# A change to a kernel

A Trainium2 kernel in Tile for eight cores. Each change is traced through the code before it is run; then its result is given, and at the end why.

## The inputs

From the reference program:

~~~python
kernel_name = 'mk_flamingo_gated_d1_seqx_r2_a8a510'
~~~

The reference program's inputs, by name, type and shape, before any split over the cores:

~~~text
x: bfloat16 [2, 2048, 512]
ctx_1024: bfloat16 [2, 154, 512]
g_xattn: bfloat16 [1]
g_ffn: bfloat16 [1]
L0_ffn_gate_w: bfloat16 [8, 512]
L0_ffn_expert_w: bfloat16 [8, 512, 512]
~~~

## The kernel

This version passes the check below. Lines that stand in the diff are not repeated here, as marked.

~~~python
# ... lines 1 to 3 stand in the diff
from concourse import mybir
A = mybir.AluOpType
AF = mybir.ActivationFunctionType
# ... lines 7 to 52 stand in the diff
    K = constants()
    bfc = lambda a: a.astype(ml_dtypes.bfloat16)
    d_ident = nc.inline_tensor(K["ident"], name="c_ident")
# ... lines 56 to 65 stand in the diff
        pT = es.enter_context(tc.psum_pool(name="pT", bufs=2))
        pD = es.enter_context(tc.psum_pool(name="pD", bufs=3))
# ... lines 68 to 216 stand in the diff
        L0 = late.enter_context(tc.sbuf_pool(name="late", bufs=1))
        WTs = []
        wv = ins["L0_ffn_expert_w"].rearrange("(z e) d c -> z (e d) c", z=2)
        def load_w(z):
            WT = L0.tile([128, 4, 2048], BF, name="WT")
            for k in range(4):
                nc.sync.dma_start_transpose(WT[:, k, :], wv[z, :, k * 128:(k + 1) * 128])
            return WT
# ... lines 225 to 234 stand in the diff
        for b in range(4):
            pt = pT.tile([128, 4, 128], BF, name="ptq", tag="t")
            for k in range(4):
                nc.tensor.transpose(pt[:, k, :], xq[:, b, k * 128:(k + 1) * 128], identb[:])
            nc.scalar.copy(xqT[:, :, b * 128:(b + 1) * 128], pt[:])
        gT = P.tile([128, 4, 8], BF, name="gT")
        pg = pT.tile([128, 4, 8], BF, name="pg", tag="t")
        for k in range(4):
            nc.tensor.transpose(pg[:, k, :], gw[:, k * 128:(k + 1) * 128], identb[0:8, 0:8])
        nc.scalar.copy(gT[:], pg[:])
        mhalf = P.tile([128, 1], F32, name="mhalf")
        nc.gpsimd.memset(mhalf[:], -0.5)
        onesb = P.tile([128, 128], BF, name="onesb")
        nc.gpsimd.memset(onesb[:], 1.0)
        psg = pT.tile([128, 8], F32, name="psg", tag="t")
        for k in range(4):
# ... lines 251 to 256 stand in the diff
            for k in range(4):
# ... lines 258 to 264 stand in the diff
        nc.gpsimd.tensor_copy(tscale[0:76, :], th[0:76, 0:1])
        for b, nr, c0 in blocks:
            ts = th[0:nr, 0:1] if b == 0 else tscale[0:nr, :]
            pc = pT.tile([nr, 8], F32, name="pc", tag="t")
            for k in range(4):
                nc.tensor.matmul(pc[:], ctxTa[:, k, c0:c0 + nr], gT[:, k, :], start=(k == 0), stop=(k == 3))
            cg = P.tile([nr, 8], F32, name=f"cgf{b}")
# ... lines 272 to 400 stand in the diff
            nc.scalar.activation(ex[:], lg[:], AF.Exp, bias=nb[:], scale=rs[:])
            mx = TL.tile([128, 8], F32, name="mx")
            den = TL.tile([128, 1], F32, name="den")
            nc.vector.scalar_tensor_tensor(mx[:], lg[:], top[:, 1:2], ex[:], A.is_ge, A.mult, accum_out=den[:])
            rd = TL.tile([128, 1], F32, name="rd")
# ... lines 406 to 428 stand in the diff
            for b in range(4):
                cc.wait_inc(cc.sems[b], 16, acquire=[every[:, b]])
        for b in range(4):
            for n in range(2):
                ov = outs[0][n].rearrange("(q b p) c -> b p q c", q=4, p=128)
                nc.sync.dma_start(out=ov[b], in_=every[:, b, 4 * n:4 * n + 4, :])
~~~

## The check

Each version is built for the chip and then run in the instruction-level simulator with its race detector on. The run must end, and the outputs must be finite and agree with the reference within bounds. A version can fail by a data race, a semaphore race, a deadlock, NaN or inf, wrong values, a read of memory that it has not written, or a refusal by the build. The simulator fills memory that was never written with NaN and refuses most reads of bytes that still belong to an earlier tile. Tile gives a tile its slot at its first write; tiles of one tag take their slots in the order in which the code first writes them, while other ready work may be reordered; a deadlock over slots is found when the kernel is built.

## Change 1, to the kernel above

~~~diff
--- before.py
+++ after.py
@@ -1,3 +1,4 @@
+import contextlib
 import numpy as np
 import ml_dtypes
 import concourse.bass as bass
@@ -7,46 +8,43 @@
 AX = mybir.AxisListType
 F32 = mybir.dt.float32
 BF = mybir.dt.bfloat16
-ET = mybir.EngineType
 BIG = 1e30
 R, T, C = 154, 2048, 512
-S = 218
-NG, FL = 7, 32
-GF0 = [0, 31, 62, 93, 124, 155, 186]
+NCH, W = 32, 64
+S = R + NCH - 1
+NU = 9
+NG, FL = 14, 14
+GF0 = [round(g * (S - FL) / (NG - 1)) for g in range(NG)]
+RP = 160
 EPS = 1e-5
+PERM = np.concatenate([np.r_[0:39], np.r_[115:154], np.r_[39:115]])
 def input_shard_spec():
     return {"x": ("core_a", None, None), "ctx_1024": ("core_a", None, None)}
-def lane_f(c):
-    return c + 32 * (c >= 32)
-def sigma(c):
-    return c + (c >= 32)
 def constants():
     k = {}
     k["ident"] = np.eye(128, dtype=np.float32)
-    sel = np.zeros((4, 128, 2, NG, 128), np.float32)
+    sel = np.zeros((4, 128, NG, 128), np.float32)
     rowi = np.zeros((4, 128, FL), np.float32)
     for q in range(4):
         for g in range(NG):
-            for u in range(17):
-                c = 16 * q + u - 1
-                m = 17 * g + u
+            for u in range(NU):
+                c = 8 * q + u - 1
+                m = NU * g + u
                 if c < 0:
                     rowi[q, m, :] = -1.0
                     continue
-                sel[q, lane_f(c), 0, g, m] = 1.0
-                sel[q, 127 - lane_f(c), 1, g, m] = 1.0
-                rowi[q, m, :] = GF0[g] + np.arange(FL) - sigma(c)
-    k["sel"] = sel.reshape(4, 128, 2 * NG * 128)
+                sel[q, 64 + c, g, m] = 1.0
+                sel[q, 32 + (NCH - 1 - c), g, m] = 1.0
+                rowi[q, m, :] = GF0[g] + np.arange(FL) - c
+    k["sel"] = sel.reshape(4, 128, NG * 128)
     k["rowi"] = rowi
-    kill = np.zeros((128, 2), np.float32)
-    kill[[0, 32, 64, 96], 0] = BIG
-    kill[:, 1] = BIG
-    kill[[0, 32], 1] = 0.0
+    kill = np.zeros((64, 1), np.float32)
+    kill[[0, 32], 0] = BIG
     k["kill"] = kill
-    ones = np.zeros((24, 128), np.float32)
-    ones[[3, 7, 11], :] = 1.0
+    ones = np.zeros((4, 128), np.float32)
+    ones[3, :] = 1.0
     k["onesel"] = ones
-    k["iota"] = np.broadcast_to(np.concatenate([np.r_[0:39], np.r_[115:154], np.r_[39:115]]).astype(np.float32), (128, R)).copy()
+    k["iota"] = np.broadcast_to(PERM.astype(np.float32), (128, R)).copy()
     return k
 def kernel(tc, ins, outs):
     nc = tc.nc
@@ -56,10 +54,9 @@
     d_sel = nc.inline_tensor(K["sel"], name="c_sel")
     d_rowi = nc.inline_tensor(K["rowi"], name="c_rowi")
     d_kill = nc.inline_tensor(K["kill"], name="c_kill")
-    d_ones = nc.inline_tensor(bfc(K["onesel"]), name="c_ones")
+    d_ones = nc.inline_tensor(K["onesel"], name="c_ones")
     d_identb = nc.inline_tensor(bfc(K["ident"]), name="c_identb")
     d_iota = nc.inline_tensor(K["iota"], name="c_iota")
-    import contextlib
     es = contextlib.ExitStack()
     with es:
         P = es.enter_context(tc.sbuf_pool(name="main", bufs=1))
@@ -68,149 +65,166 @@
         pH = es.enter_context(tc.psum_pool(name="pH", bufs=1))
         early = contextlib.ExitStack()
         E0 = early.enter_context(tc.sbuf_pool(name="early", bufs=1))
+        wave = contextlib.ExitStack()
+        WV = wave.enter_context(tc.sbuf_pool(name="wave", bufs=1, side="right"))
         x = ins["x"][0]
         ctx = ins["ctx_1024"][0]
         pid = nc.sync.partition_id()
         q = pid % 4
+        ORDER = (0, 3, 1, 2)
+        xn, xT = {}, {}
+        xv = x.rearrange("(n t p) c -> n p t c", p=128, t=4)
+        def load_nat(n):
+            xn[n] = E0.tile([128, 4, C], BF, name=f"xn{n}")
+            for z in range(2):
+                nc.sync.dma_start(out=xn[n][:, 2 * z:2 * z + 2, :], in_=xv[n][:, 2 * z:2 * z + 2, :])
+        def load_tr(n):
+            xT[n] = E0.tile([128, 4, 512], BF, name=f"xT{n}")
+            for k in range(4):
+                nc.sync.dma_start_transpose(xT[n][:, k, :], x[n * 512:(n + 1) * 512, k * 128:(k + 1) * 128])
+        identb = P.tile([128, 128], BF, name="identb")
+        nc.scalar.dma_start(out=identb[:], in_=d_identb[:])
         cx = [P.tile([78, C], BF, name="cx0"), P.tile([76, C], BF, name="cx1")]
         nc.scalar.dma_start(out=cx[0][0:39, :], in_=ctx[0:39, :])
         nc.scalar.dma_start(out=cx[0][39:78, :], in_=ctx[115:154, :])
+        load_nat(0)
+        load_nat(3)
         nc.scalar.dma_start(out=cx[1][:], in_=ctx[39:115, :])
-        identb = P.tile([128, 128], BF, name="identb")
-        nc.scalar.dma_start(out=identb[:], in_=d_identb[:])
-        xn = E0.tile([128, 16, C], BF, name="xn")
-        xv = x.rearrange("(t p) c -> p t c", p=128)
-        for i in range(4):
-            nc.sync.dma_start(out=xn[:, 4 * i:4 * i + 4, :], in_=xv[:, 4 * i:4 * i + 4, :])
-        xT = E0.tile([128, 4, T], BF, name="xT")
-        for k in range(4):
-            nc.sync.dma_start_transpose(xT[:, k, :], x[:, k * 128:(k + 1) * 128])
-        onesel = P.tile([24, 128], BF, name="onesel")
-        nc.scalar.dma_start(out=onesel[:], in_=d_ones[:])
         ident = P.tile([128, 128], F32, name="ident")
         nc.scalar.dma_start(out=ident[:], in_=d_ident[:])
-        kill = P.tile([128, 2], F32, name="kill")
+        onesel = P.tile([4, 128], F32, name="onesel")
+        nc.scalar.dma_start(out=onesel[:], in_=d_ones[:])
+        kill = P.tile([64, 1], F32, name="kill")
         nc.scalar.dma_start(out=kill[:], in_=d_kill[:])
-        iota = P.tile([128, R], F32, name="iota")
-        nc.scalar.dma_start(out=iota[:], in_=d_iota[:])
-        dD = nc.dram_tensor("dD", [2, 282, T], F32)
-        big = E0.tile([128, T], F32, name="big")
+        load_tr(0)
+        load_tr(3)
+        load_nat(1)
+        load_nat(2)
+        load_tr(1)
+        load_tr(2)
+        dD = nc.dram_tensor("dD", [2, 4, 170, 512], F32)
+        dDv = dD[:].rearrange("h n r c -> (h n) r c")
+        big = E0.tile([8, 512], F32, name="big")
         nc.gpsimd.memset(big[:], BIG)
-        for h in range(2):
-            nc.gpsimd.dma_start(out=dD[h, 0:64, :], in_=big[0:64, :])
-            nc.gpsimd.dma_start(out=dD[h, 218:282, :], in_=big[64:128, :])
+        for r0 in (0, 162):
+            nc.gpsimd.dma_start(out=dDv[:, r0:r0 + 8, :].rearrange("a r c -> r a c"),
+                                in_=big[:].unsqueeze(1).to_broadcast([8, 8, 512]))
+        DR = WV.tile([128, S + 1, W + 1], F32, name="DR")
+        Dk, rt = DR[0:64], DR[64:128]
+        NB = 4
+        mt = [P.tile([64, W + 1], F32, name=f"mt{i}") for i in range(NB)]
+        nc.gpsimd.memset(Dk[:, 0:24, :], BIG)
+        nc.gpsimd.memset(Dk[:, 161:S, :], BIG)
+        nc.gpsimd.tensor_copy(Dk[:, 0:S, 0:1], kill[:].unsqueeze(2).to_broadcast([64, S, 1]))
+        nc.gpsimd.memset(mt[0][:], BIG)
+        nc.gpsimd.memset(mt[0][0:1, 1:2], 0.0)
+        nc.gpsimd.memset(mt[0][32:33, 1:2], 0.0)
+        nc.gpsimd.memset(rt[:, 0, :], BIG)
         ctxTa = P.tile([128, 4, R + 1], BF, name="ctxTa")
-        nc.vector.memset(ctxTa[:, :, R:R + 1], 1.0)
+        nc.gpsimd.memset(ctxTa[:, :, R:R + 1], 1.0)
         ctxTd = P.tile([128, 4, R], BF, name="ctxTd")
-        augA = P.tile([24, R], BF, name="augA")
-        augD = P.tile([24, R], BF, name="augD")
-        for b, nr, c0 in ((0, 78, 0), (1, 76, 78)):
+        augA = P.tile([4, R], F32, name="augA")
+        augD = P.tile([4, R], F32, name="augD")
+        def context(b, nr, c0):
             pt = pT.tile([128, 4, 128], BF, name="pt", tag="t")
             for k in range(4):
                 nc.tensor.transpose(pt[:, k, 0:nr], cx[b][:, k * 128:(k + 1) * 128], identb[0:nr, 0:nr])
             nc.scalar.copy(ctxTa[:, :, c0:c0 + nr], pt[:, :, 0:nr])
-            nc.vector.tensor_copy(ctxTd[:, :, c0:c0 + nr], pt[:, :, 0:nr][:, :, ::-1])
+            nc.scalar.copy(ctxTd[:, :, c0:c0 + nr], pt[:, :, 0:nr][:, :, ::-1])
             Qc = E0.tile([78, 4], F32, name="Qc")
             sq = E0.tile([78, C], BF, name="sq")
             nc.vector.memset(Qc[:], 0.0)
             nc.vector.memset(Qc[:, 1:2], 1.0)
             nc.scalar.activation(sq[0:nr, :], cx[b][:], AF.Square, accum_out=Qc[0:nr, 0:1])
-            nc.vector.tensor_reduce(Qc[0:nr, 2:3], cx[b][:], AX.X, A.add)
-            cv = E0.tile([78, 24], BF, name="cv")
-            r1 = E0.tile([78, 4], F32, name="r1")
-            r2 = E0.tile([78, 4], F32, name="r2")
-            nc.vector.tensor_copy(cv[:, 0:4], Qc[:])
-            nc.vector.tensor_tensor(r1[:], Qc[:], cv[:, 0:4], A.subtract)
-            nc.vector.tensor_copy(cv[:, 12:16], r1[:])
-            nc.vector.tensor_tensor(r2[:], r1[:], cv[:, 12:16], A.subtract)
-            nc.vector.tensor_copy(cv[:, 20:24], r2[:])
-            nc.vector.tensor_copy(cv[:, 4:8], cv[:, 0:4])
-            nc.vector.tensor_copy(cv[:, 8:12], cv[:, 0:4])
-            nc.vector.tensor_copy(cv[:, 16:20], cv[:, 12:16])
-            pa = pT.tile([24, 128], BF, name="pa", tag="t")
-            nc.tensor.transpose(pa[:, 0:nr], cv[0:nr, :], identb[0:nr, 0:nr])
+            nc.scalar.activation(sq[0:nr, :], cx[b][:], AF.Copy, accum_out=Qc[0:nr, 2:3])
+            pa = pT.tile([4, 128], F32, name="pa", tag="t")
+            nc.tensor.transpose(pa[:, 0:nr], Qc[0:nr, :], ident[0:nr, 0:nr])
             nc.scalar.copy(augA[:, c0:c0 + nr], pa[:, 0:nr])
-            nc.vector.tensor_copy(augD[:, c0:c0 + nr], pa[:, 0:nr][:, ::-1])
-        st = E0.tile([128, 16, 6], F32, name="st")
-        for t in range(16):
-            nc.vector.bn_stats(st[:, t, :], xn[:, t, :])
-        Q = P.tile([128, 16, 4], F32, name="Q")
-        w = [P.tile([128, 16], F32, name=f"w{i}") for i in range(5)]
-        me, mo = st[:, :, 1], st[:, :, 4]
-        nc.vector.tensor_tensor(w[0][:], me, mo, A.add)
-        nc.vector.tensor_tensor(w[1][:], me, mo, A.subtract)
-        nc.vector.tensor_tensor(w[2][:], st[:, :, 2], st[:, :, 5], A.add)
-        nc.vector.scalar_tensor_tensor(w[1][:], w[1][:], 0.25, w[1][:], A.mult, A.mult)
-        nc.vector.scalar_tensor_tensor(w[2][:], w[2][:], 1.0 / C, w[1][:], A.mult, A.add)
-        ve = P.tile([128, 16], F32, name="ve")
-        nc.vector.tensor_scalar(ve[:], w[2][:], EPS, None, A.add)
-        nc.scalar.activation(w[4][:], ve[:], AF.Sqrt)
-        nc.vector.reciprocal(w[3][:], w[4][:])
-        nc.vector.tensor_scalar(Q[:, :, 2], w[0][:], -0.5, None, A.mult)
-        nc.vector.tensor_scalar(Q[:, :, 3], w[3][:], -2.0, None, A.mult)
-        nc.vector.tensor_scalar(Q[:, :, 0], w[4][:], -0.5, None, A.mult)
-        nc.vector.scalar_tensor_tensor(Q[:, :, 1], w[2][:], -256.0, w[3][:], A.mult, A.mult)
-        V = E0.tile([128, 16, 24], BF, name="V")
-        e1 = P.tile([128, 16, 4], F32, name="e1")
-        e2 = P.tile([128, 16, 4], F32, name="e2")
-        nc.vector.tensor_copy(V[:, :, 0:4], Q[:])
-        nc.vector.tensor_tensor(e1[:], Q[:], V[:, :, 0:4], A.subtract)
-        nc.vector.tensor_copy(V[:, :, 4:8], e1[:])
-        nc.vector.tensor_tensor(e2[:], e1[:], V[:, :, 4:8], A.subtract)
-        nc.vector.tensor_copy(V[:, :, 8:12], e2[:])
-        nc.gpsimd.tensor_copy(V[:, :, 12:20], V[:, :, 0:8])
-        nc.gpsimd.tensor_copy(V[:, :, 20:24], V[:, :, 0:4])
-        taug = E0.tile([24, T], BF, name="taug")
+            nc.scalar.copy(augD[:, c0:c0 + nr], pa[:, 0:nr][:, ::-1])
+        BL = ((0, 78, 0), (1, 76, 78))
+        context(*BL[0])
+        taug, R2 = {}, {}
+        def stats(ns):
+            st = E0.tile([128, 8, 6], F32, name="st")
+            for i, n in enumerate(ns):
+                for t in range(4):
+                    nc.vector.bn_stats(st[:, 4 * i + t, :], xn[n][:, t, :])
+            Q = E0.tile([128, 8, 4], F32, name="Q")
+            w = [E0.tile([128, 8], F32, name=f"w{i}") for i in range(5)]
+            me, mo = st[:, :, 1], st[:, :, 4]
+            nc.vector.tensor_tensor(w[1][:], me, mo, A.subtract)
+            nc.vector.tensor_tensor(w[2][:], st[:, :, 2], st[:, :, 5], A.add)
+            nc.vector.tensor_tensor(w[0][:], me, mo, A.add)
+            nc.vector.scalar_tensor_tensor(w[1][:], w[1][:], 0.25, w[1][:], A.mult, A.mult)
+            nc.vector.tensor_scalar(w[2][:], w[2][:], 1.0 / C, EPS, A.mult, A.add)
+            nc.vector.tensor_scalar(Q[:, :, 2], w[0][:], -0.5, None, A.mult)
+            nc.vector.tensor_tensor(w[2][:], w[2][:], w[1][:], A.add)
+            nc.scalar.activation(w[4][:], w[2][:], AF.Sqrt)
+            nc.vector.tensor_scalar(w[1][:], w[2][:], -EPS, -256.0, A.add, A.mult)
+            nc.vector.reciprocal(w[3][:], w[4][:])
+            nc.vector.tensor_scalar(Q[:, :, 0], w[4][:], -0.5, None, A.mult)
+            nc.vector.tensor_scalar(Q[:, :, 3], w[3][:], -2.0, None, A.mult)
+            nc.vector.tensor_tensor(Q[:, :, 1], w[1][:], w[3][:], A.mult)
+            for i, n in enumerate(ns):
+                pv = pT.tile([4, 512], F32, name="pv", tag="t")
+                for t in range(4):
+                    nc.tensor.transpose(pv[:, t * 128:(t + 1) * 128], Q[:, 4 * i + t, :], ident[:])
+                taug[n] = E0.tile([4, 512], F32, name=f"taug{n}")
+                (nc.vector.tensor_copy if i else nc.scalar.copy)(taug[n][:], pv[:])
+            for n in ns:
+                pr = pD.tile([78, 512], F32, name="pr", tag="d")
+                nc.tensor.matmul(pr[:], onesel[:, 0:78], taug[n][:], start=True, stop=True)
+                R2[n] = E0.tile([78, 512], F32, name=f"R2{n}")
+                nc.scalar.copy(R2[n][:], pr[:])
+        def dist(b, h, n, vec):
+            _, nr, c0 = BL[b]
+            cT, au = (ctxTd, augD) if h == 0 else (ctxTa, augA)
+            m = n if h == 0 else 3 - n
+            rv = (lambda ap: ap) if h == 0 else (lambda ap: ap[:, ::-1])
+            pd = pD.tile([78, 512], F32, name="pd", tag="d")
+            for k in range(4):
+                nc.tensor.matmul(pd[0:nr, :], cT[:, k, c0:c0 + nr], rv(xT[m][:, k, :]), start=(k == 0), stop=False)
+            nc.tensor.matmul(pd[0:nr, :], au[:, c0:c0 + nr], rv(taug[m][:]), start=False, stop=True)
+            dq = E0.tile([78, 512], F32, name="dq", bufs=4)
+            if vec:
+                nc.vector.scalar_tensor_tensor(dq[0:nr, :], pd[0:nr, :], 0.0, rv(R2[m][0:nr, :]), A.min, A.mult)
+            else:
+                dn = E0.tile([78, 512], F32, name="dn", bufs=2)
+                nc.scalar.activation(dn[0:nr, :], pd[0:nr, :], AF.Relu, scale=-1.0)
+                nc.gpsimd.tensor_tensor(dq[0:nr, :], dn[0:nr, :], rv(R2[m][0:nr, :]), A.mult)
+            de = E0.tile([78, 512], F32, name="de", bufs=4)
+            nc.scalar.activation(de[0:nr, :], dq[0:nr, :], AF.Sqrt, scale=1.0 if vec else -1.0)
+            if b == 0:
+                first, second = (39, 0) if h == 0 else (39, 0)
+                nc.sync.dma_start(out=dD[h, n, 123:162, :], in_=de[39:78, :])
+                nc.sync.dma_start(out=dD[h, n, 8:47, :], in_=de[0:39, :])
+            else:
+                nc.sync.dma_start(out=dD[h, n, 47:123, :], in_=de[0:76, :])
+        def fetch(h, n, a, b):
+            off = ((h * 4 + n) * 170 + 161 - a) * 512
+            src = bass.AP(dD, off, [[512 + W, 8], [-512, b - a], [1, W]])
+            l0 = 32 * h + 8 * n
+            nc.sync.dma_start(out=Dk[l0:l0 + 8, 8 * n + a:8 * n + b, 1:W + 1], in_=src)
+        stats((0, 3))
         for h in range(2):
-            pv = pT.tile([24, 8, 128], BF, name="pv", tag="t")
-            for t in range(8):
-                nc.tensor.transpose(pv[:, t, :], V[:, 8 * h + t, :], identb[:])
-            nc.scalar.copy(taug[:, h * 1024:(h + 1) * 1024], pv[:].rearrange("p a b -> p (a b)"))
-        R2 = E0.tile([128, T], F32, name="R2")
+            dist(0, h, 0, True)
+            fetch(h, 0, 0, 39)
+        stats((1, 2))
+        for n in (1, 2, 3):
+            for h in range(2):
+                dist(0, h, n, n == 1)
+                fetch(h, n, 0, 39)
+        context(*BL[1])
         for n in range(4):
-            pr = pD.tile([128, 512], F32, name="pr", tag="d")
-            nc.tensor.matmul(pr[:], onesel[:], taug[:, n * 512:(n + 1) * 512], start=True, stop=True)
-            nc.scalar.copy(R2[:, n * 512:(n + 1) * 512], pr[:])
-        for b, nr, c0 in ((0, 78, 0), (1, 76, 78)):
             for h in range(2):
-                cT, au = (ctxTd, augD) if h == 0 else (ctxTa, augA)
-                dq = E0.tile([78, T], F32, name="dq", bufs=2)
-                for n in range(4):
-                    pd = pD.tile([78, 512], F32, name="pd", tag="d")
-                    sl = slice(n * 512, (n + 1) * 512)
-                    rv = (lambda ap: ap[:, sl]) if h == 0 else (lambda ap: ap[:, ::-1][:, sl])
-                    for k in range(4):
-                        nc.tensor.matmul(pd[0:nr, :], cT[:, k, c0:c0 + nr], rv(xT[:, k, :]), start=(k == 0), stop=False)
-                    nc.tensor.matmul(pd[0:nr, :], au[:, c0:c0 + nr], rv(taug[:]), start=False, stop=True)
-                    nc.vector.scalar_tensor_tensor(dq[0:nr, sl], pd[0:nr, :], 0.0, rv(R2[0:nr, :]), A.min, A.mult)
-                    nc.scalar.activation(dq[0:nr, sl], dq[0:nr, sl], AF.Sqrt)
-                if b == 0:
-                    nc.sync.dma_start(out=dD[h, 64:103, :], in_=dq[0:39, :])
-                    nc.sync.dma_start(out=dD[h, 179:218, :], in_=dq[39:78, :])
-                else:
-                    nc.sync.dma_start(out=dD[h, 103:179, :], in_=dq[0:76, :])
-        wave = contextlib.ExitStack()
-        WV = wave.enter_context(tc.sbuf_pool(name="wave", bufs=1, side="right"))
-        Dk = WV.tile([128, S, 34], F32, name="Dk")
-        rt = WV.tile([128, S + 1, 34], F32, name="rt")
-        nt = WV.tile([128, S, 32], F32, name="nt")
-        NB = 6
-        mt = [P.tile([128, 34], F32, name=f"mt{i}") for i in range(NB)]
-        nc.gpsimd.tensor_copy(Dk[:, :, 0:2], kill[:, 0:1].unsqueeze(2).to_broadcast([128, S, 2]))
-        nc.gpsimd.memset(Dk[:, :, 1:2], 0.0)
-        for i in range(NB):
-            nc.gpsimd.memset(mt[i][:], BIG)
-        nc.gpsimd.memset(mt[0][0:1, 2:3], 0.0)
-        nc.gpsimd.memset(mt[0][32:33, 2:3], 0.0)
-        nc.gpsimd.memset(rt[:, 0, :], BIG)
-        pieces = [(0, 12), (12, 39), (39, 70), (70, 110), (110, 164), (164, S)]
-        for (a, b) in pieces:
+                dist(1, h, n, False)
+                fetch(h, n, 39, 77)
+        for n in range(4):
             for h in range(2):
-                for z in range(2):
-                    off = (217 - a + 33 * z) * T + 32 * z * 32 + h * 282 * T
-                    src = bass.AP(dD, off, [[T + 32, 32], [-T, b - a], [1, 32]])
-                    l0 = 64 * z + 32 * h
-                    nc.sync.dma_start(out=Dk[l0:l0 + 32, a:b, 2:34], in_=src)
+                fetch(h, n, 77, 115)
+        for n in range(4):
+            for h in range(2):
+                fetch(h, n, 115, 161)
         early.close()
         X0 = es.enter_context(tc.sbuf_pool(name="products", bufs=1))
         late = contextlib.ExitStack()
@@ -225,10 +239,10 @@
         xq = P.tile([128, 4, C], BF, name="xq")
         nc.sync.dma_start(out=xq[:], in_=x.rearrange("(q b p) c -> q p b c", q=4, p=128)[bass.ds(q, 1)].rearrange("o p b c -> (o p) b c"))
         gw = P.tile([8, C], BF, name="gw")
-        nc.sync.dma_start(out=gw[:], in_=ins["L0_ffn_gate_w"][:])
+        nc.gpsimd.dma_start(out=gw[:], in_=ins["L0_ffn_gate_w"][:])
         g2 = P.tile([128, 2], BF, name="g2")
-        nc.sync.dma_start(out=g2[:, 0:1], in_=ins["g_xattn"][:].unsqueeze(0).to_broadcast([128, 1]))
-        nc.sync.dma_start(out=g2[:, 1:2], in_=ins["g_ffn"][:].unsqueeze(0).to_broadcast([128, 1]))
+        nc.gpsimd.dma_start(out=g2[:, 0:1], in_=ins["g_xattn"][:].unsqueeze(0).to_broadcast([128, 1]))
+        nc.gpsimd.dma_start(out=g2[:, 1:2], in_=ins["g_ffn"][:].unsqueeze(0).to_broadcast([128, 1]))
         th = P.tile([128, 2], F32, name="th")
         nc.scalar.activation(th[:], g2[:], AF.Tanh)
         xqT = P.tile([128, 4, 512], BF, name="xqT")
@@ -251,6 +265,8 @@
             nc.tensor.matmul(psg[:], onesb[:], gT[:, k, :], start=(k == 0), stop=(k == 3))
         SG = P.tile([128, 8], F32, name="SG")
         nc.scalar.copy(SG[:], psg[:])
+        iota = P.tile([128, R], F32, name="iota")
+        nc.gpsimd.dma_start(out=iota[:], in_=d_iota[:])
         XG = P.tile([128, 4, 8], F32, name="XG")
         px = pT.tile([128, 4, 8], F32, name="px", tag="t")
         for b in range(4):
@@ -258,7 +274,10 @@
                 nc.tensor.matmul(px[:, b, :], xqT[:, k, b * 128:(b + 1) * 128], gT[:, k, :], start=(k == 0), stop=(k == 3))
         nc.scalar.copy(XG[:], px[:])
         blocks = ((0, 78, 0), (1, 77, 78))
-        CW = [X0.tile([nr, 8, 512], BF, name=f"CW{b}") for b, nr, _ in blocks]
+        CWd = nc.dram_tensor("CWd", [8, RP, C], BF)
+        zero = L0.tile([RP - R - 1, 8, C], BF, name="zero")
+        nc.gpsimd.memset(zero[:], 0.0)
+        nc.gpsimd.dma_start(out=CWd[:, R + 1:RP, :].rearrange("e i c -> i e c"), in_=zero[:])
         CG = [P.tile([nr, 16], BF, name=f"CG{b}") for b, nr, _ in blocks]
         tscale = P.tile([128, 1], F32, name="tscale")
         nc.gpsimd.memset(tscale[64:128, :], 1.0)
@@ -272,129 +291,148 @@
             nc.scalar.mul(cg[:], pc[:], ts)
             nc.gpsimd.tensor_copy(CG[b][:, 0:8], cg[:])
             nc.gpsimd.tensor_tensor(CG[b][:, 8:16], cg[:], CG[b][:, 0:8], A.subtract)
+        CWp = X0.tile([128, 10, 512], BF, name="CWp")
         XW = X0.tile([128, 4, 8, 512], BF, name="XW")
         for z in range(2):
             WT = load_w(z)
             for b, nr, c0 in blocks:
                 ts = th[0:nr, 0:1] if b == 0 else tscale[0:nr, :]
+                cwt = L0.tile([nr, 4, 512], BF, name=f"cwt{b}")
                 for e in range(4):
                     pw = pD.tile([nr, 512], F32, name="pw", tag="d")
                     for k in range(4):
                         nc.tensor.matmul(pw[:], ctxTa[:, k, c0:c0 + nr], WT[:, k, e * 512:(e + 1) * 512], start=(k == 0), stop=(k == 3))
-                    nc.scalar.mul(CW[b][:, 4 * z + e, :], pw[:], ts)
+                    nc.scalar.mul(cwt[:, e, :], pw[:], ts)
+                nc.gpsimd.dma_start(out=CWd[4 * z:4 * z + 4, c0:c0 + nr, :].rearrange("e i c -> i e c"), in_=cwt[:])
             for b in range(4):
                 for e in range(4):
                     pw = pD.tile([128, 512], F32, name="pw", tag="d")
                     for k in range(4):
                         nc.tensor.matmul(pw[:], xqT[:, k, b * 128:(b + 1) * 128], WT[:, k, e * 512:(e + 1) * 512], start=(k == 0), stop=(k == 3))
                     nc.scalar.copy(XW[:, b, 4 * z + e, :], pw[:])
+        for e in range(8):
+            nc.gpsimd.dma_start(out=CWp[16 * e:16 * e + 16, :, :], in_=CWd[e].rearrange("(m i) c -> i m c", i=16))
         late.close()
+        warm = P.tile([1, 1], F32, name="warm")
+        nc.scalar.activation(warm[:], th[0:1, 0:1], AF.Exp)
         rot = [31] + list(range(31))
         for s in range(S):
             m = mt[s % NB]
             nc.vector.tensor_tensor_scan(rt[:, s + 1, :], m[:], Dk[:, s, :], BIG, A.min, A.add)
             if s + 1 < S:
-                m1, m2 = mt[(s + 1) % NB], mt[(s + 2) % NB]
-                nc.vector.stream_shuffle(m1[:, 0:1], rt[:, s + 1, 33:34], rot)
-                nc.vector.tensor_tensor(m1[:, 2:34], rt[:, s + 1, 1:33], rt[:, s + 1, 2:34], A.min)
-                nc.vector.tensor_tensor(m2[64:128, 1:2], m1[0:64, 0:1], kill[0:64, 1:2], A.add)
-            nc.vector.tensor_tensor(nt[:, s, :], rt[:, s + 1, 1:33], rt[:, s, 1:33], A.min)
+                m1 = mt[(s + 1) % NB]
+                nc.vector.stream_shuffle(m1[:, 0:1], rt[:, s + 1, W:W + 1], rot)
+                nc.vector.tensor_tensor(m1[:, 1:W + 1], rt[:, s + 1, 0:W], rt[:, s + 1, 1:W + 1], A.min)
+            nc.vector.tensor_tensor(Dk[32:64, s, 0:W], rt[32:64, s + 1, 0:W], rt[32:64, s, 0:W], A.min)
             if s == 0:
-                nc.vector.memset(nt[32:33, 0, 0:1], 0.0)
-        sel = P.tile([128, 2, NG, 128], F32, name="sel")
-        nc.sync.dma_start(out=sel[:], in_=d_sel[bass.ds(q, 1), :, :].rearrange("o p (a g m) -> (o p) a g m", a=2, g=NG))
+                nc.vector.memset(Dk[32:33, 0, 0:1], 0.0)
+        sel = P.tile([128, NG, 128], F32, name="sel")
+        nc.sync.dma_start(out=sel[:], in_=d_sel[bass.ds(q, 1), :, :].rearrange("o p (g m) -> (o p) g m", g=NG))
         rowi = P.tile([128, FL], F32, name="rowi")
         nc.sync.dma_start(out=rowi[:], in_=d_rowi[bass.ds(q, 1), :, :].rearrange("o p f -> (o p) f"))
-        H = [pH.tile([128, 16, 32], F32, name=f"H{j}") for j in range(2)]
+        FH = FL // 2
+        H = [pH.tile([128, FH, W], F32, name=f"H{j}") for j in range(2)]
         jobs = []
         for g in range(NG):
             for j in range(2):
-                f = GF0[g] + 16 * j
-                jobs.append((max(f + 15, 217 - f), g, j, f))
+                f = GF0[g] + FH * j
+                jobs.append((max(f + FH - 1, S - 1 - f), g, j, f))
         jobs.sort()
         cnt = [0, 0]
         for _, g, j, f in jobs:
             cnt[j] += 1
-            nrev = nt[:, 202 - f:218 - f, :][:, ::-1, ::-1]
-            nc.tensor.matmul(H[j][:], sel[:, 0, g, :], rt[:, f + 1:f + 17, 2:34], start=(cnt[j] == 1), stop=False)
-            nc.tensor.matmul(H[j][:], sel[:, 1, g, :], nrev, start=False, stop=(cnt[j] == NG))
-        hm = P.tile([128, 2, 32], F32, name="hm")
+            nrev = Dk[32:64, S - f - FH:S - f, 0:W][:, ::-1, ::-1]
+            nc.tensor.matmul(H[j][:], sel[64:96, g, :], rt[0:32, f + 1:f + 1 + FH, 1:W + 1], start=(cnt[j] == 1), stop=False)
+            nc.tensor.matmul(H[j][:], sel[32:64, g, :], nrev, start=False, stop=(cnt[j] == NG))
+        hm = P.tile([128, 2, W], F32, name="hm")
         for j in range(2):
             nc.vector.tensor_reduce(hm[:, j, :], H[j][:].rearrange("p f k -> p k f"), AX.X, A.min)
-        hmin = P.tile([128, 32], F32, name="hmin")
+        hmin = P.tile([128, W], F32, name="hmin")
         nc.vector.tensor_tensor(hmin[:], hm[:, 0, :], hm[:, 1, :], A.min)
-        p1 = pT.tile([32, 128], F32, name="p1", tag="t")
+        NM = NG * NU
+        p1 = pT.tile([W, 128], F32, name="p1", tag="t")
         nc.tensor.transpose(p1[:], hmin[:], ident[:])
-        best = P.tile([32, 17], F32, name="best")
-        nc.vector.tensor_reduce(best[:], p1[:, 0:119].rearrange("p (g u) -> p u g", g=NG), AX.X, A.min)
-        bestx = P.tile([32, 128], F32, name="bestx")
-        nc.vector.memset(bestx[:], 0.0)
-        nc.vector.tensor_copy(bestx[:, 0:119].rearrange("p (g u) -> p g u", g=NG), best[:].unsqueeze(1).to_broadcast([32, NG, 17]))
-        p2 = pT.tile([128, 32], F32, name="p2", tag="t")
-        nc.tensor.transpose(p2[:], bestx[:], ident[0:32, 0:32])
-        bb = P.tile([128, 32], F32, name="bb")
-        nc.vector.tensor_copy(bb[:], p2[:])
-        E = P.tile([128, 2, 16, 32], BF, name="E")
+        Eq = P.tile([128, FL, W], BF, name="Eq")
         for j in range(2):
-            nc.vector.tensor_tensor(E[:, j], H[j][:], bb[:].unsqueeze(1).to_broadcast([128, 16, 32]), A.is_equal)
-        EI = P.tile([128, 32, 32], BF, name="EI")
-        nc.vector.tensor_tensor(EI[:], E[:].rearrange("p j f k -> p (j f) k"), rowi[:].unsqueeze(2).to_broadcast([128, FL, 32]), A.mult)
-        hx = P.tile([128, 32], F32, name="hx")
-        nc.vector.tensor_reduce(hx[:], EI[:].rearrange("p f k -> p k f"), AX.X, A.max)
-        p3 = pT.tile([32, 128], F32, name="p3", tag="t")
+            nc.vector.tensor_tensor(Eq[:, FH * j:FH * j + FH], H[j][:], hmin[:].unsqueeze(1).to_broadcast([128, FH, W]), A.is_equal)
+        nc.vector.tensor_tensor(Eq[:], Eq[:], rowi[:].unsqueeze(2).to_broadcast([128, FL, W]), A.mult)
+        hx = P.tile([128, W], F32, name="hx")
+        nc.vector.tensor_reduce(hx[:], Eq[:].rearrange("p f k -> p k f"), AX.X, A.max)
+        p3 = pT.tile([W, 128], F32, name="p3", tag="t")
         nc.tensor.transpose(p3[:], hx[:], ident[:])
-        hi = P.tile([32, 17], F32, name="hi")
-        nc.vector.tensor_reduce(hi[:], p3[:, 0:119].rearrange("p (g u) -> p u g", g=NG), AX.X, A.max)
-        sh = P.tile([32, 17], F32, name="sh")
+        best = P.tile([W, NU], F32, name="best")
+        gu = lambda t: t[:, 0:NM].rearrange("p (g u) -> p g u", g=NG)
+        nc.vector.tensor_reduce(best[:], gu(p1).rearrange("p g u -> p u g"), AX.X, A.min)
+        win = P.tile([W, NG, NU], F32, name="win")
+        nc.vector.tensor_tensor(win[:], gu(p1), best[:].unsqueeze(1).to_broadcast([W, NG, NU]), A.is_equal)
+        nc.vector.tensor_tensor(win[:], win[:], gu(p3), A.mult)
+        hi = P.tile([W, NU], F32, name="hi")
+        nc.vector.tensor_reduce(hi[:], win[:].rearrange("p g u -> p u g"), AX.X, A.max)
+        sh = P.tile([W, NU], F32, name="sh")
         nc.vector.stream_shuffle(sh[:], hi[:], rot)
-        lo = P.tile([32, 17], F32, name="lo")
-        nc.vector.scalar_tensor_tensor(lo[:, 1:17], sh[:, 1:17], 1.0, hi[:, 1:17], A.add, A.min)
-        nc.vector.scalar_tensor_tensor(lo[0:1, 1:17], sh[0:1, 0:16], 1.0, hi[0:1, 1:17], A.add, A.min)
+        lo = P.tile([W, NU], F32, name="lo")
+        nc.vector.scalar_tensor_tensor(lo[:, 1:NU], sh[:, 1:NU], 1.0, hi[:, 1:NU], A.add, A.min)
+        sx = P.tile([W, NU], F32, name="sx")
+        nc.vector.tensor_copy(sx[0:1, 1:NU], sh[32:33, 0:NU - 1])
+        nc.vector.tensor_copy(sx[32:33, 1:NU], sh[0:1, 1:NU])
+        for k in (0, 32):
+            nc.vector.scalar_tensor_tensor(lo[k:k + 1, 1:NU], sx[k:k + 1, 1:NU], 1.0, hi[k:k + 1, 1:NU], A.add, A.min)
         hl = P.tile([128, 2, 4], F32, name="hl")
-        for m in range(4):
+        for m in range(2):
             for n, v in enumerate((hi, lo)):
-                eng = nc.vector if n else nc.scalar
                 (nc.vector.tensor_copy if n else nc.scalar.copy)(
-                    hl[32 * m:32 * m + 32, n, :], v[:, 1:17].rearrange("k (b m) -> k m b", m=4)[:, m, :])
+                    hl[W * m:W * m + W, n, :], v[:, 1:NU].rearrange("k (b m) -> k m b", m=2)[:, m, :])
         wave.close()
         TL = es.enter_context(tc.sbuf_pool(name="tail", bufs=2, side="right"))
         xout = TL.tile([128, 4, C], BF, name="xout", bufs=1)
         every = TL.tile([128, 4, 8, C], BF, name="every", bufs=1)
-        M = P.tile([128, 4, R + 1], BF, name="M")
-        ge = P.tile([128, R], BF, name="ge")
-        for b in range(4):
+        M = TL.tile([128, 4, RP], BF, name="M", bufs=1)
+        nc.gpsimd.memset(M[:, :, R:RP], 0.0)
+        D = [dict() for _ in range(4)]
+        def s1(b):
+            d = D[b]
+            ge = TL.tile([128, R], BF, name="ge")
             nc.vector.tensor_scalar(ge[:], iota[:], hl[:, 1, b:b + 1], None, A.is_ge)
             nc.vector.scalar_tensor_tensor(M[:, b, 0:R], iota[:], hl[:, 0, b:b + 1], ge[:], A.is_le, A.mult)
-        for b in range(4):
-            Pn = [TL.tile([78, 128], BF, name="Pn0"), TL.tile([76, 128], BF, name="Pn1")]
+            pm = pT.tile([78, 2, 128], BF, name="pm", tag="t")
             for h, (r0, r1) in enumerate(((0, 78), (78, 154))):
-                pm = pT.tile([78, 128], BF, name="pm", tag="t")
-                nc.tensor.transpose(pm[0:r1 - r0, :], M[:, b, r0:r1], identb[:])
-                nc.scalar.copy(Pn[h][:], pm[0:r1 - r0, :])
+                nc.tensor.transpose(pm[0:r1 - r0, h, :], M[:, b, r0:r1], identb[:])
+            Pn = TL.tile([78, 2, 128], BF, name="Pn")
+            nc.scalar.copy(Pn[:, 0, :], pm[:, 0, :])
+            nc.scalar.copy(Pn[0:76, 1, :], pm[0:76, 1, :])
+            d["Pn"] = Pn
+        def s2(b):
+            d = D[b]
+            Pn = d["Pn"]
             pe = pD.tile([128, 512], F32, name="pe", tag="d")
-            nc.tensor.matmul(pe[:], Pn[0][:], cx[0][:], start=True, stop=False)
-            nc.tensor.matmul(pe[:], Pn[1][:], cx[1][:], start=False, stop=True)
-            pl = pT.tile([128, 16], F32, name="pl", tag="t")
-            nc.tensor.matmul(pl[:], Pn[0][:], CG[0][:], start=True, stop=False)
-            nc.tensor.matmul(pl[:], Pn[1][:], CG[1][0:76, :], start=False, stop=True)
-            y = TL.tile([128, 512], F32, name="y")
+            nc.tensor.matmul(pe[:], Pn[:, 0, :], cx[0][:], start=True, stop=False)
+            nc.tensor.matmul(pe[:], Pn[0:76, 1, :], cx[1][:], start=False, stop=True)
+            pl = pT.tile([128, 8], F32, name="pl", tag="t")
+            nc.tensor.matmul(pl[:], ident[:], XG[:, b, :], start=True, stop=False)
+            for v in range(2):
+                nc.tensor.matmul(pl[:], Pn[:, 0, :], CG[0][:, 8 * v:8 * v + 8], start=False, stop=False)
+                nc.tensor.matmul(pl[:], Pn[0:76, 1, :], CG[1][0:76, 8 * v:8 * v + 8], start=False, stop=(v == 1))
+            y = TL.tile([128, 512], F32, name="y", bufs=4)
             nc.vector.scalar_tensor_tensor(y[:], pe[:], th[:, 0:1], xq[:, b, :], A.mult, A.add)
             bs = TL.tile([128, 6], F32, name="bs")
             nc.vector.bn_stats(bs[:], y[:])
             mv = TL.tile([128, 2], F32, name="mv")
             nc.vector.bn_aggr(mv[:], bs[:])
+            ve = TL.tile([128, 1], F32, name="ve")
+            nc.vector.tensor_scalar(ve[:], mv[:, 1:2], EPS, None, A.add)
             rs = TL.tile([128, 1], F32, name="rs")
-            nc.vector.tensor_scalar(mv[:, 1:2], mv[:, 1:2], EPS, None, A.add)
-            nc.gpsimd.tensor_tensor(rs[:], mv[:, 1:2], mhalf[:], A.pow)
-            lg = TL.tile([128, 8], F32, name="lg")
-            nc.vector.tensor_tensor(lg[:], XG[:, b, :], pl[:, 0:8], A.add)
-            nc.vector.tensor_tensor(lg[:], lg[:], pl[:, 8:16], A.add)
+            nc.gpsimd.tensor_tensor(rs[:], ve[:], mhalf[:], A.pow)
             nm = TL.tile([128, 1], F32, name="nm")
             nc.vector.tensor_scalar(nm[:], mv[:, 0:1], -1.0, None, A.mult)
-            nc.vector.tensor_copy(M[:, b, R:R + 1], nm[:])
-            nc.vector.scalar_tensor_tensor(lg[:], SG[:], nm[:], lg[:], A.mult, A.add)
+            nc.gpsimd.tensor_copy(M[:, b, R:R + 1], nm[:])
+            lg = TL.tile([128, 8], F32, name="lg")
+            nc.vector.scalar_tensor_tensor(lg[:], SG[:], nm[:], pl[:], A.mult, A.add)
             top = TL.tile([128, 8], F32, name="top")
             nc.vector.max(top[:], lg[:])
+            d.update(y=y, rs=rs, lg=lg, top=top)
+        def s3(b):
+            d = D[b]
+            y, rs, lg, top = d["y"], d["rs"], d["lg"], d["top"]
             nb = TL.tile([128, 1], F32, name="nb")
             nc.vector.scalar_tensor_tensor(nb[:], top[:, 0:1], -1.0, rs[:], A.mult, A.mult)
             ex = TL.tile([128, 8], F32, name="ex")
@@ -406,23 +444,34 @@
             nc.vector.reciprocal(rd[:], den[:])
             rg = TL.tile([128, 1], F32, name="rg")
             nc.vector.scalar_tensor_tensor(rg[:], rs[:], th[:, 1:2], rd[:], A.mult, A.mult)
-            ae = TL.tile([128, 8], BF, name="ae")
+            ae = TL.tile([128, 8], F32, name="ae")
             nc.vector.tensor_scalar(ae[:], mx[:], rg[:], None, A.mult)
+            Ap = TL.tile([128, 10, 8, 16], BF, name="Ap")
             Dg = TL.tile([128, 8, 128], BF, name="Dg")
-            nc.vector.tensor_tensor(Dg[:], identb[:].unsqueeze(1).to_broadcast([128, 8, 128]), ae[:].unsqueeze(2).to_broadcast([128, 8, 128]), A.mult)
-            Pa = [TL.tile([78, 8, 128], BF, name="Pa0"), TL.tile([77, 8, 128], BF, name="Pa1")]
-            for h, nr, c0 in blocks:
-                for z in range(2):
-                    pp = pD.tile([nr, 512], F32, name="pp", tag="d")
-                    nc.tensor.matmul(pp[:], M[:, b, c0:c0 + nr], Dg[:, 4 * z:4 * z + 4, :].rearrange("p e t -> p (e t)"), start=True, stop=True)
-                    nc.scalar.copy(Pa[h][:, 4 * z:4 * z + 4, :].rearrange("p e t -> p (e t)"), pp[:])
+            nc.vector.tensor_tensor(Ap[:], M[:, b, :].rearrange("p (m i) -> p m i", i=16).unsqueeze(2).to_broadcast([128, 10, 8, 16]),
+                                    ae[:].unsqueeze(1).unsqueeze(3).to_broadcast([128, 10, 8, 16]), A.mult)
+            for e in range(8):
+                nc.vector.tensor_scalar(Dg[:, e, :], identb[:], ae[:, e:e + 1], None, A.mult)
+            d.update(Ap=Ap, Dg=Dg)
+        def s4(b):
+            d = D[b]
+            Pp = TL.tile([128, 10, 128], BF, name="Pp")
+            for z in range(2):
+                pp = pT.tile([128, 5, 128], BF, name="pp", tag="t")
+                for m in range(5):
+                    nc.tensor.transpose(pp[:, m, :], d["Ap"][:, 5 * z + m].rearrange("p e i -> p (e i)"), identb[:])
+                nc.scalar.copy(Pp[:, 5 * z:5 * z + 5, :], pp[:])
             po = pD.tile([128, 512], F32, name="po", tag="d")
             for e in range(8):
-                nc.tensor.matmul(po[:], Dg[:, e, :], XW[:, b, e, :], start=(e == 0), stop=False)
-            for h in range(2):
-                for e in range(8):
-                    nc.tensor.matmul(po[:], Pa[h][:, e, :], CW[h][:, e, :], start=False, stop=(h == 1 and e == 7))
-            nc.vector.tensor_tensor(xout[:, b, :], po[:], y[:], A.add)
+                nc.tensor.matmul(po[:], d["Dg"][:, e, :], XW[:, b, e, :], start=(e == 0), stop=False)
+            for m in range(10):
+                nc.tensor.matmul(po[:], Pp[:, m, :], CWp[:, m, :], start=False, stop=(m == 9))
+            nc.vector.tensor_tensor(xout[:, b, :], po[:], d["y"][:], A.add)
+        st = (s1, s2, s3, s4)
+        for t in range(7):
+            for k in range(3, -1, -1):
+                if 0 <= t - k < 4:
+                    st[k](t - k)
         with tc.collective(replica_groups=[list(range(8))], shared_outs=[every[:, b] for b in range(4)], sems=4) as cc:
             for b in range(4):
                 cc.remote_dma_broadcast_einops(every[:, b], xout[:, b, :], remote_sem=cc.sems[b], repeat="R p f -> S p R f")
~~~

### Trace

1. The diff, hunk by hunk.
- Constants: `NCH, W = 32, 64`, `S = 185`, `NU = 9`, `NG, FL = 14, 14`; `sel` becomes [4,128,14,128], with ones at partitions `64 + c` and `32 + (NCH - 1 - c)`; `kill` is [64,1]; `onesel` is [4,128] F32.
- Loads: `xn`/`xT` are split into four; `dD` becomes [2,4,170,512]; one tile `DR` [128,186,65] holds `Dk` (partitions 0:64) and `rt` (64:128); `mt` has four tiles.
- Context, statistics and distances: F32 augmentation rows of K=4, `dist`, `fetch`.
- Expert weights: a DRAM bounce `CWd` [8,160,512] into `CWp` [128,10,512].
- Wave: 64 lanes; `nt` is folded into `Dk[32:64, s, 0:W]`.
- Join: `H[j]` [128,7,64], K=32 matmuls from `sel[64:96]` and `sel[32:64]`; new argmin tail.
- Tail: stages s1 to s4, `Ap`, `Pp`, `M` widened to 160.

2. Rows in `dD`. Does each dist row land where fetch looks? `fetch` reads row 161 - s' + l, so row i = s' - l sits at 161 - i. For h=0, b=0, `ctxTd` is reversed: `de[39+u]` is context row 38 - u and goes to dD row 123 + u = 161 - (38 - u). `de[0]` is row 153, at dD row 8. For b=1, `de[p]` is row 114 - p, at 47 + p. For h=1, context row p is at 8 + p, which is reversed row 153 - p. Columns use `m = 3 - n` and `[:, ::-1]`. All agree.

3. Is every dD row written before its fetch? Fetch (0,39) reads rows 123 to 168: the write `123:162` plus the fill `162:170`. Fetch (39,77) reads 85 to 129, after `47:123`. Fetch (77,115) reads 47 to 91. Fetch (115,161) reads 1 to 53: fill 0:8, data 8:47 and 47:123. The code writes all of them earlier, and the accesses are in its dependency history. Closed.

4. Does `Dk` have holes? Chunk n fills steps 8n to 8n+160. n=0: 0..160, and 161..184 come from `memset(Dk[:, 161:S, :])`. n=3: 24..184, and 0..23 come from the first memset. n=1: 8..168, both ends covered. Column 0 comes from `kill`. Closed.

5. Distance arithmetic. `pd` sums c·x - 0.5·std·|c|² - 256·var/std - mean·sum(c); times R2 = -2/std this is the squared distance. On the other path `Relu(scale=-1)` gives -min(pd,0), times R2 is nonpositive, and Sqrt with scale -1 restores the sign. `w[2]` holds var+EPS, and `-EPS` then `-256` gives Q1. `pv` is [4,512] F32, one bank. GpSimd reads only `dn` and `R2`, both SBUF. Closed.

6. Wave, s=0: `mt[0]` is BIG with zeros at lanes 0 and 32, column 1; `rt[:, 1]` starts from these. Then `m1` columns 0 and 1..64 are all written, by the shuffle and the min. s=3 writes `mt[0]` for s=4; s=184 writes no `m1`. The scan's inputs both start at partition 0; the min's inputs both start at partition 64 or both at 96. BIG sums stay near 1e32, because each row restarts at initial BIG. `Dk[32:64, s, 0:W]` is overwritten only after scan s reads it. Closed.

7. Join indices. `GF0` = 0,13,26,39,53,...,158,171. The gaps are at most 14, so coverage is full. Last f = 178: rt rows 179:186, Dk rows 0:7. First f = 0: Dk rows 178:185. Step s pairs with 184 - s, lane 31 - c, reversed k. 14·9 = 126 output rows fit 128. The operands' partitions agree: `sel[64:96]` with `rt[0:32]` (physical 64:96), `sel[32:64]` with `Dk[32:64]`.

8. What orders the two join matmuls? `nc.tensor.matmul(H[j][:], sel[64:96, g, :], rt[0:32, ...])` is followed at once by `nc.tensor.matmul(H[j][:], sel[32:64, g, :], nrev, ...)`. Each has K=32. The Trainium skill's TensorE page takes the row of the tile position from the operands' start partitions, so these are row tiles 64 and 32, and matmuls on different row groups run concurrently, starts about 4 ns apart. Both write 7·64 = 448 fp32 columns on 128 partitions of one bank: `H[j]` is 1792 bytes, inside one 2 KiB bank.

9. Could queue order close it? The PSUM page says different row tiles may not access one bank at the same time, that software must synchronise them, and that error 1004 was measured at four or more fp32 columns per matmul. Tile leaves two TensorE instructions to queue order, explicitly not enough across row tiles. Completion order does not separate the writes either, since they overlap while streaming. The removed version used full `sel[:, 0, g, :]` and `sel[:, 1, g, :]`, K=128, occupying every row group, so there the order held. All 28 jobs have the new shape, and no instruction of another engine stands between the two matmuls of a pair. The suspicion does not close.

10. The other small-K matmuls. The K=4 augment matmul starts at partition 0 and follows K=128 matmuls, which use row group 0 too, so it shares rows with them. Pn of K=78 and 76 starts at 0 as well. No pair of disjoint row tiles there.

11. Argmin tail. `p1` and `p3` take the two slots of tag t. For c<0, H is 0 and rowi is -1, so hi is -1 and the first lo is 0. `sh[0]` is hi[31] and `sh[32]` is hi[63]; `sx[32]` takes `sh[0]`, `sx[0]` takes `sh[32]` one u earlier. `hl` maps u-1 = 2b+m. Values up to 184 are exact in bf16. Closed.

12. Products. `CWd` rows 0:78, 78:155 and the zeros 155:160 are all written before the read into `CWp`; partition 16e+i matches `(e i)` of `Ap`. `M[:, b]` has 0:154 from s1, 154 from `nm`, the rest from the memset. With k running 3 to 0, s4(b) precedes s3(b+1) and s3(b) precedes s2(b+1), so two buffers suffice; `y` has four. Closed.

13. Weighing. Data flow, indices and values trace correctly. The one standing fault is the pair of matmuls from row tiles 64 and 32 into the bank of `H[j]`, present in every join job on every schedule. What is less sure is whether the check models it. The forecast is a PSUM bank conflict between two TensorE writes.

Verdict before the run: it fails with a data race (chance of passing: 36 in 100).

### Result

The version failed with a data race.

~~~text
concourse.bass_interp.WorkerRaceCondition: Worker process crashed during simulation: 1 (exit code 1), 2 (exit code 1), 3 (exit code 1), 4 (exit code 1), 5 (exit code 1), 6 (exit code 1), 7 (exit code 1), 8 (exit code 1)
Worker 1 raised bass_rust.PsumBankConflict: PSUM bank conflict (core 0): PE WRITE(H1_1723) and the earlier PE WRITE(H1_1723) both use PSUM bank 6, partitions 0-31, and nothing orders them: the earlier instruction is PE instruction #279 and engine PE is only synchronized with PE instructions through #278. PSUM collision: two Tensor Engine matmuls from different row tiles (stationary operands at SBUF partitions 64 and 32, tiling mode 32x128) write the same PSUM bank quadrant (partitions 0-127 and 0-127) without ordering. The PE array runs different row tiles of one tiling mode concurrently; on t [cut]
Prior Instruction I-1724 :  PE Matmult wait:S[DVE_88]>=420 out=[dt.float32@H1_1723_set:[[448, 128], [1, 448]]] in=[dt.float32@DR_163_set+779416:[[12090, 32], [65, 7], [1, 64]], dt.float32@sel_1718_set+115456:[[1792, 32], [1, 128]]] start_tensor_calc=True stop_tensor_calc=False tile_size=(32, 128) tile_position=(64, 0)  layer=timed_kernel
Current Instruction I-1725 :  PE Matmult wait:S[DVE_88]>=447 out=[dt.float32@H1_1723_set:[[448, 128], [1, 448]]] in=[dt.float32@DR_163_set+393313:[[12090, 32], [-65, 7], [-1, 64]], dt.float32@sel_1718_set+58112:[[1792, 32], [1, 128]]] start_tensor_calc=False stop_tensor_calc=False tile_size=(32, 128) tile_position=(32, 0)  layer=timed_kernel
Prior Instruction Traceback:
File "kernel.py", line 345, in kernel
nc.tensor.matmul(H[j][:], sel[64:96, g, :], rt[0:32, f + 1:f + 1 + FH, 1:W + 1], start=(cnt[j] == 1), stop=False)
~~~

## Trying a fix

Step 8 found it, and step 9 left it open. Prior I-1724 is the `sel[64:96]` matmul at tile_position (64, 0), current I-1725 the `sel[32:64]` one at (32, 0); both write H1_1723, bank 6. A repair must give both matmuls one row tile.

~~~diff
--- before.py
+++ after.py
@@ -24,5 +24,5 @@
     k = {}
     k["ident"] = np.eye(128, dtype=np.float32)
-    sel = np.zeros((4, 128, NG, 128), np.float32)
+    sel = np.zeros((4, 128, 2, NG, 128), np.float32)
     rowi = np.zeros((4, 128, FL), np.float32)
     for q in range(4):
@@ -34,8 +34,8 @@
                     rowi[q, m, :] = -1.0
                     continue
-                sel[q, 64 + c, g, m] = 1.0
-                sel[q, 32 + (NCH - 1 - c), g, m] = 1.0
+                sel[q, 64 + c, 0, g, m] = 1.0
+                sel[q, 96 + (NCH - 1 - c), 1, g, m] = 1.0
                 rowi[q, m, :] = GF0[g] + np.arange(FL) - c
-    k["sel"] = sel.reshape(4, 128, NG * 128)
+    k["sel"] = sel.reshape(4, 128, 2 * NG * 128)
     k["rowi"] = rowi
     kill = np.zeros((64, 1), np.float32)
@@ -324,9 +324,9 @@
                 nc.vector.stream_shuffle(m1[:, 0:1], rt[:, s + 1, W:W + 1], rot)
                 nc.vector.tensor_tensor(m1[:, 1:W + 1], rt[:, s + 1, 0:W], rt[:, s + 1, 1:W + 1], A.min)
-            nc.vector.tensor_tensor(Dk[32:64, s, 0:W], rt[32:64, s + 1, 0:W], rt[32:64, s, 0:W], A.min)
+            nc.vector.tensor_tensor(rt[32:64, s, 0:W], rt[32:64, s + 1, 0:W], rt[32:64, s, 0:W], A.min)
             if s == 0:
-                nc.vector.memset(Dk[32:33, 0, 0:1], 0.0)
-        sel = P.tile([128, NG, 128], F32, name="sel")
-        nc.sync.dma_start(out=sel[:], in_=d_sel[bass.ds(q, 1), :, :].rearrange("o p (g m) -> (o p) g m", g=NG))
+                nc.vector.memset(rt[32:33, 0, 0:1], 0.0)
+        sel = P.tile([128, 2, NG, 128], F32, name="sel")
+        nc.sync.dma_start(out=sel[:], in_=d_sel[bass.ds(q, 1), :, :].rearrange("o p (a g m) -> (o p) a g m", a=2, g=NG))
         rowi = P.tile([128, FL], F32, name="rowi")
         nc.sync.dma_start(out=rowi[:], in_=d_rowi[bass.ds(q, 1), :, :].rearrange("o p f -> (o p) f"))
@@ -342,7 +342,7 @@
         for _, g, j, f in jobs:
             cnt[j] += 1
-            nrev = Dk[32:64, S - f - FH:S - f, 0:W][:, ::-1, ::-1]
-            nc.tensor.matmul(H[j][:], sel[64:96, g, :], rt[0:32, f + 1:f + 1 + FH, 1:W + 1], start=(cnt[j] == 1), stop=False)
-            nc.tensor.matmul(H[j][:], sel[32:64, g, :], nrev, start=False, stop=(cnt[j] == NG))
+            nrev = rt[:, S - f - FH:S - f, 0:W][:, ::-1, ::-1]
+            nc.tensor.matmul(H[j][:], sel[64:128, 0, g, :], rt[:, f + 1:f + 1 + FH, 1:W + 1], start=(cnt[j] == 1), stop=False)
+            nc.tensor.matmul(H[j][:], sel[64:128, 1, g, :], nrev, start=False, stop=(cnt[j] == NG))
         hm = P.tile([128, 2, W], F32, name="hm")
         for j in range(2):
~~~

Both matmuls now take K=64 from partition 64, one row tile, so queue order suffices. The reverse minimum replaces `rt[32:64, s]` only after `m1` and the previous minimum have read it. Zero weights meet only written, finite rows 0 to 185. `sel` grows by 7168 bytes per partition, which the counted tiles leave room for. The remaining risk is a fault in the tail or the collective that the stop at the join hid. Chance of passing: 84 in 100.

The patched version passed the check.

The run confirms that the join pair and everything after it pass the check; the patched version was not run on a chip. The patch cures the fault and keeps the change: the reverse minimum still reuses a wave tile. It costs `sel` a second plane and makes some forward matmuls wait one wave step longer. "A repair must give both matmuls one row tile" is false: a semaphore wait between the writes of the two row tiles would serve, or separate banks whose parts are added afterwards.

## Why change 1 failed

The deciding rule is in the Trainium skill's PSUM page: different row tiles may not access one bank at the same time, and software must order them. Before the change both matmuls had K=128 and shared every row group, so queue order was enough.

A chip would be harmed too: the skill measured error 1004 at four or more columns. The reported pair may be spread by its wait, but at f = 92 the first operand (step 98) is the later, so the second can start at once (not run).

The trace in hindsight. The forecast before the first run was right. Steps 8 and 9 decided it, and they hold on row tiles, bank and queue order.

One phrase in step 9 holds for the order of the code and for dependencies, but not in time for the reported pair: "no instruction of another engine stands between the two matmuls of a pair". At f = 86 the first needs wave step 92 and the second step 98, and their DVE waits are 420 and 447. Vector work may run between them, though it orders no PE write. For the same reason this pair need not start about 4 ns apart or overlap while streaming, as steps 8 and 9 suppose; nothing orders the two writes all the same.

The counts recomputed hold: 28 jobs, 448 columns, 1792 bytes, last f = 178. Step 13's doubt whether the check models the conflict is settled. The failing run ended at the join, so it did not test step 11 or the stages of the tail in step 12; the patched version keeps those parts and passed with them.

To carry over. When a change narrows matmul operands to partition slices, take the row tile from each start partition and look for two different row tiles writing one PSUM bank with nothing but queue order between them. If the cure widens them with zero weights, check that every newly read byte was written and is finite.
